# Six-layer stack: recurrent, memory, two mixtures, sparse and cross attention

A Trainium2 kernel in raw Bass, and a series of changes to it. Each change is traced through the code, then its result is given.

The kernel passes 8 sequences of 256 tokens through six layers, in 4 groups of 2 sequences, so that one group fills 512 token columns. The sync engine loads weights and activations, the tensor engine multiplies and transposes into the eight banks of `ps`, and the scalar and vector engines evacuate the banks and, with the gpsimd engine, do the elementwise work in shared SBUF buffers. Explicit semaphores, whose targets in the group loop are a fixed count per group times the group index plus an offset, order the engines, and `layer_done` rises by 6 per group. During `mixture_top2` of one group, the engines already begin the recurrent layer of the next group, in banks 5, 6 and 7, through `rec_shift`, `rec_project`, `rec_projected` and the calls that follow them.

## The inputs

The reference program's inputs, by name, type and shape:

~~~text
x: float32 [8, 256, 128]
ctx_1024: float32 [8, 512, 128]
L0_attn_ln_att_g: float32 [128]
L0_attn_ln_att_b: float32 [128]
L0_attn_ln_ffn_g: float32 [128]
L0_attn_ln_ffn_b: float32 [128]
L0_attn_att_time_decay: float32 [128]
L0_attn_att_time_first: float32 [128]
L0_attn_att_mix_k: float32 [128]
L0_attn_att_mix_v: float32 [128]
L0_attn_att_mix_r: float32 [128]
L0_attn_att_wk: float32 [128, 128]
L0_attn_att_wv: float32 [128, 128]
L0_attn_att_wr: float32 [128, 128]
L0_attn_att_wo: float32 [128, 128]
L0_attn_ffn_mix_k: float32 [128]
L0_attn_ffn_mix_r: float32 [128]
L0_attn_ffn_wk: float32 [128, 512]
L0_attn_ffn_wv: float32 [512, 128]
L0_attn_ffn_wr: float32 [128, 128]
L0_xattn_q_w: float32 [128, 128]
L0_xattn_k_w: float32 [128, 128]
L0_xattn_norm_w: float32 [128]
L0_xattn_gate_w: float32 [128, 128]
L0_xattn_gate_b: float32 [128]
L0_ffn_Wr: float32 [8, 128]
L0_ffn_W1: float32 [8, 128, 512]
L0_ffn_b1: float32 [8, 512]
L0_ffn_Wo: float32 [512, 128]
L0_ffn_bo: float32 [128]
L0_ffn_gamma: float32 [128]
L0_ffn_beta: float32 [128]
L1_attn_W_attn: float32 [128, 384]
L1_attn_b_attn: float32 [384]
L1_attn_W_proj: float32 [128, 128]
L1_attn_b_proj: float32 [128]
L1_xattn_Wq: float32 [1024, 128]
L1_xattn_bq: float32 [1024]
L1_xattn_Wk: float32 [1024, 128]
L1_xattn_bk: float32 [1024]
L1_xattn_Wv: float32 [1024, 128]
L1_xattn_bv: float32 [1024]
L1_xattn_Wo: float32 [128, 1024]
L1_ffn_Wr: float32 [128, 8]
L1_ffn_br: float32 [8]
L1_ffn_W1: float32 [8, 128, 512]
L1_ffn_b1: float32 [8, 512]
L1_ffn_W2: float32 [8, 512, 128]
L1_ffn_b2: float32 [8, 128]
~~~

## The kernel

This version passes the check below. Parts that the changes do not touch are left out, as marked.

~~~python
from contextlib import ExitStack
import concourse.bass as bass
from concourse import mybir
F32 = mybir.dt.float32
BF16 = mybir.dt.bfloat16
U32 = mybir.dt.uint32
ALU = mybir.AluOpType
ACT = mybir.ActivationFunctionType
AX = mybir.AxisListType
P = 128
D = 128
BATCH, SEQ, CTX = 8, 256, 512
GROUP = 2
ITERS = BATCH // GROUP
TOK = GROUP * SEQ
TT = TOK // P
QT = SEQ // P
KT = CTX // P
CT = GROUP * KT
LIN = 512
HT = LIN // P
E = 8
NH, HD = 16, 8
CB = 8
KW = CB + P
XH, DK = 16, 64
PAIRS = XH // 2
CAP = max(1, int(SEQ / E * 1.25))
SLOTS = E * CAP
SB = (SLOTS + P - 1) // P
MASKED = -1.0e30
R_LNG, R_LNB, R_FLNG, R_FLNB, R_DECAY, R_FIRST, R_MK, R_MV, R_MR, R_FMK, R_FMR, R_NORMW = range(12)
R_BATT = 12
R_BQ = 14
R_BK = R_BQ + PAIRS
R_BV = R_BK + PAIRS
R_B1 = R_BV + PAIRS
R_B2 = R_B1 + E * HT
N_COL = R_B2 + E
V_GATEB, V_BV, V_BO, V_BPROJ, V_GAMMA, V_BETA, V_NORMW = range(7)
V_BR = 7 * D
N_ROW = V_BR + E
# ... lines 43 to 52 left out
):
    with ExitStack() as stack:
        def sb(name, shape, dt=F32):
            return stack.enter_context(nc.sbuf_tensor(name, shape, dt))
        def semaphore(name):
            return stack.enter_context(nc.semaphore(name))
# ... lines 59 to 74 left out
        w1b = sb("w1b", [P, E, LIN])
        w2b = sb("w2b", [P, E, HT, D])
        col_rows = sb("col_rows", [N_COL, D])
        cols = sb("cols", [P, N_COL])
        decay_w = sb("decay_w", [P, 1])
        decay_e = sb("decay_e", [P, 1])
        bq_scaled = sb("bq_scaled", [P, PAIRS])
        battq_scaled = sb("battq_scaled", [P, 1])
        rows = sb("rows", [1, N_ROW])
        gamma_bc, beta_bc, normw_bc = (sb(n, [P, D]) for n in ("gamma_bc", "beta_bc", "normw_bc"))
        ident = sb("ident", [P, P])
        ident_bf = sb("ident_bf", [P, P], BF16)
        causal = sb("causal", [P, P], BF16)
        sparse = sb("sparse", [P, QT * KW], BF16)
        before = sb("before", [P, P], BF16)
        ones_bf = sb("ones_bf", [P, P], BF16)
        ones = sb("ones", [1, P])
        pick = sb("pick", [E, E, P], BF16)
        head_mask = sb("head_mask", [P, NH])
# ... lines 94 to 103 left out
            def __init__(self):
                self.at = 0
# ... lines 106 to 124 left out
        X = sb("X", [P, TT, D])
        Y = sb("Y", [P, TT, D])
        NHAT = sb("NHAT", [P, TT, D])
        XT = sb("XT", [P, TOK])
# ... lines 129 to 158 left out
        XE = big2[:, 0:2, :]
        qT, kT = sb("qT", [P, TOK]), sb("kT", [P, TOK])
        V = sb("V", [P, TT, D])
        Vs = sb("Vs", [CB, GROUP, D])
        qm = sparse_c(2, TOK)
        SP_ = sparse_c(2, TT, KW)
# ... lines 165 to 169 left out
        O = sb("O", [P, TT, D])
        OT = sb("OT", [P, TOK])
# ... lines 172 to 181 left out
        A = sb("A", [P, TT, E])
# ... lines 183 to 187 left out
        xb = mix_c(GROUP, SLOTS)
        hid = mix_c(2, HT, GROUP * CAP)
        yT = mix_c(GROUP, SLOTS)
        ySl = mix_c(GROUP, SB, D)
        def by_seq(view):
            return view.rearrange("p (b s) -> p b s", b=GROUP)
        def flat(view):
            return view[:, :, :].rearrange("p t d -> p (t d)")
        zk, zv, zr = by_seq(qT[:, :]), by_seq(kT[:, :]), by_seq(qpT[:, :])
        dT, kS, vS = by_seq(OT[:, :]), by_seq(nT[:, :]), by_seq(flat(V))
        rS, o_new, rec = by_seq(flat(O)), by_seq(flat(nTok)), by_seq(flat(alpha))
        ex = [by_seq(big[:, i, :]) for i in range(4)]
        b2v, bv_, t_num, t_den = (by_seq(big2[:, i, :]) for i in range(4))
        ps = stack.enter_context(nc.psum_tensor("ps", [P, 8, 512], F32))
        def bank(i):
            return ps[:, i, :]
        def tiles(i):
            return ps[:, i, :].rearrange("p (t d) -> p t d", t=TT)
        def seqs(i):
            return ps[:, i, :].rearrange("p (b s) -> p b s", b=GROUP)
        psf = ps[:, :, :].rearrange("p b n -> p (b n)")
        weights_loaded = semaphore("weights_loaded")
        consts_ready = semaphore("consts_ready")
        wT_ps = semaphore("wT_ps")
        wT_sb = semaphore("wT_sb")
        cols_ready = semaphore("cols_ready")
        x_loaded, ctx_loaded, out_stored = (semaphore(n) for n in ("x_loaded", "ctx_loaded", "out_stored"))
        RNS, LNS = 3, 6
        rvar_ready, rrstd_ready = semaphore("rvar_ready"), semaphore("rrstd_ready")
        var_ready, rstd_ready = semaphore("var_ready"), semaphore("rstd_ready")
        p_ready, tnum_ready = semaphore("p_ready"), semaphore("tnum_ready")
        xhat_ready, hT_ps, hT_ready = semaphore("xhat_ready"), semaphore("hT_ps"), semaphore("hT_ready")
        mix_ready, kvr_ps, kvr_ready = semaphore("mix_ready"), semaphore("kvr_ps"), semaphore("kvr_ready")
        wkv_arg, wkv_exp = semaphore("wkv_arg"), semaphore("wkv_exp")
        b2v_ready, bv_ready, wkv_ready = semaphore("b2v_ready"), semaphore("bv_ready"), semaphore("wkv_ready")
        att_ps = semaphore("att_ps")
        kf_ps, kf_relu, kf_ready = semaphore("kf_ps"), semaphore("kf_relu"), semaphore("kf_ready")
        rf_ps, rf_ready, ffn_ps = semaphore("rf_ps"), semaphore("rf_ready"), semaphore("ffn_ps")
        LAYERS = 6
        layer_done = semaphore("layer_done")
        xT_ps, xT_ready = semaphore("xT_ps"), semaphore("xT_ready")
        ctxT_ps, ctxT_ready = semaphore("ctxT_ps"), semaphore("ctxT_ready")
        ssq_ready, rms_ready, nhat_ready = semaphore("ssq_ready"), semaphore("rms_ready"), semaphore("nhat_ready")
        ntok_ready, nT_ps, nT_ready = semaphore("ntok_ready"), semaphore("nT_ps"), semaphore("nT_ready")
        gate_ps, alpha_ready = semaphore("gate_ps"), semaphore("alpha_ready")
        qp_ps, qp_ready = semaphore("qp_ps"), semaphore("qp_ready")
        lg_ps, lg_max, lg_exp = semaphore("lg_ps"), semaphore("lg_max"), semaphore("lg_exp")
        pT_ps, pT_ready, av_ps = semaphore("pT_ps"), semaphore("pT_ready"), semaphore("av_ps")
        route_ps, onehot_ready = semaphore("route_ps"), semaphore("onehot_ready")
        ohT_ps, ohT_ready = semaphore("ohT_ps"), semaphore("ohT_ready")
        pick_ps, xe_ready = semaphore("pick_ps"), semaphore("xe_ready")
        pre_ps, inter_ready, moe_ps = semaphore("pre_ps"), semaphore("inter_ready"), semaphore("moe_ps")
        qkv_ps, qk_ready, v_ready = semaphore("qkv_ps"), semaphore("qk_ready"), semaphore("v_ready")
        qm_ready, s_ps, s_max, s_exp = (semaphore(n) for n in ("qm_ready", "s_ps", "s_max", "s_exp"))
        sT_ps, sT_ready, sTs_ready = (semaphore(n) for n in ("sT_ps", "sT_ready", "sTs_ready"))
        so_ps, so_ready = semaphore("so_ps"), semaphore("so_ready")
        oT_ps, oT_ready, proj_ps = semaphore("oT_ps"), semaphore("oT_ready"), semaphore("proj_ps")
        NS = 2 * TT
        staged = semaphore("staged")
        q_ps, k_ps, vx_ps = semaphore("q_ps"), semaphore("k_ps"), semaphore("vx_ps")
        q_ready, k_ready = semaphore("q_ready"), semaphore("k_ready")
        vx_ready = semaphore("vx_ready")
        c_ps, c_max, c_exp = (semaphore(n) for n in ("c_ps", "c_max", "c_exp"))
        cT_ps, cT_even, cT_odd = semaphore("cT_ps"), semaphore("cT_even"), semaphore("cT_odd")
        o_ps, o_ready, ctT_ps, ctT_ready = (semaphore(n) for n in ("o_ps", "o_ready", "ctT_ps", "ctT_ready"))
        wo_ps, wo_added = semaphore("wo_ps"), semaphore("wo_added")
        r1_ps, e1_arg, e1_exp = semaphore("r1_ps"), semaphore("e1_arg"), semaphore("e1_exp")
        two_hot, pos_ps, disp_ready = semaphore("two_hot"), semaphore("pos_ps"), semaphore("disp_ready")
        comb_ready, combT_ps, combT_ready = semaphore("comb_ready"), semaphore("combT_ps"), semaphore("combT_ready")
        xb_ps, xb_ready = semaphore("xb_ps"), semaphore("xb_ready")
        hid_ps, hid_ready = semaphore("hid_ps"), semaphore("hid_ready")
        y_ps, y_ready = semaphore("y_ps"), semaphore("y_ready")
        ysl_ps, ysl_ready, comb_ps = semaphore("ysl_ps"), semaphore("ysl_ready"), semaphore("comb_ps")
        def one_row(v):
            return v.rearrange("(a n) -> a n", a=1)
        def half(w, n):
            return w.rearrange("(t p) n -> p t n", p=P)
        loads = [
            (wk[:, :], att_wk), (wv[:, :], att_wv), (wr[:, :], att_wr), (wo[:, :], att_wo),
            (fwk[:, :], ffn_wk), (fwv[:, :, :], half(ffn_wv, D)), (fwr[:, :], ffn_wr),
            (qw[:, :], q_w), (kw[:, :], k_w), (gw_raw[:, :], gate_w),
            (wr0_raw[:, :], m0_wr), (b1a[:, :], m0_b1), (wo0[:, :, :], half(m0_wo, D)),
            (wattn[:, :], a1_w), (wproj[:, :], a1_wp), (wr1[:, :], m1_wr),
            (xw_raw[:, 0, :, :], half(x1_wq, D)), (xw_raw[:, 1, :, :], half(x1_wk, D)),
            (xw_raw[:, 2, :, :], half(x1_wv, D)),
            (xw_raw[:, 3, :, :], x1_wo.rearrange("p (j f) -> p j f", f=P)),
            (w1a[:, :, :], m0_w1.rearrange("e c h -> c e h")),
            (w1b[:, :, :], m1_w1.rearrange("e c h -> c e h")),
        ] + [(w2b[:, e, :, :], half(m1_w2[e, :, :], D)) for e in range(E)]
        for row, v in ((R_LNG, ln_att_g), (R_LNB, ln_att_b), (R_FLNG, ln_ffn_g), (R_FLNB, ln_ffn_b),
                       (R_DECAY, time_decay), (R_FIRST, time_first), (R_MK, mix_k), (R_MV, mix_v),
                       (R_MR, mix_r), (R_FMK, ffn_mix_k), (R_FMR, ffn_mix_r), (R_NORMW, norm_w)):
            loads.append((col_rows[row:row + 1, :], one_row(v)))
        loads += [
            (col_rows[R_BATT:R_BATT + 2, :], a1_b[0:2 * D].rearrange("(j p) -> j p", p=P)),
            (col_rows[R_BQ:R_BQ + PAIRS, :], x1_bq.rearrange("(j p) -> j p", p=P)),
            (col_rows[R_BK:R_BK + PAIRS, :], x1_bk.rearrange("(j p) -> j p", p=P)),
            (col_rows[R_BV:R_BV + PAIRS, :], x1_bv.rearrange("(j p) -> j p", p=P)),
            (col_rows[R_B1:R_B1 + E * HT, :], m1_b1.rearrange("e (h p) -> (e h) p", p=P)),
            (col_rows[R_B2:R_B2 + E, :], m1_b2),
        ]
        for i, v in enumerate((gate_b, a1_b[2 * D:3 * D], m0_bo, a1_bp, m0_gamma, m0_beta, norm_w)):
            loads.append((rows[0:1, i * D:(i + 1) * D], one_row(v)))
        loads.append((rows[0:1, V_BR:V_BR + E], one_row(m1_br)))
        def row_of(i):
            return rows[0:1, i * D:(i + 1) * D]
        def col(i):
            return cols[:, i:i + 1]
        weight_turns = []
        for w in range(4):
            for g in range(0, PAIRS, 4):
                weight_turns.append(([xw_raw[:, w, g + i, :] for i in range(4)], xwT[:, w, g:g + 4, :]))
        weight_turns.append(([gw_raw[:, :]], gwT[:, :]))
        weight_turns.append(([wr0_raw[:, :]], wr0T[:, :]))
        weight_turns.append(([col_rows[:, :]], cols[:, :]))
        N_TURNS = len(weight_turns)
        N_SETUP = N_TURNS + 4
# ... lines 305 to 313 left out
        def _(sp):
            def load_x(it):
                sp.dma_start(X0[:, :, :], at(x_v, it)).then_inc(x_loaded, 16)
            def load_ctx(it):
                sp.dma_start(ctx[:, :, :], at(ctx_v, it)).then_inc(ctx_loaded, 16)
            def store(it):
                sp.wait_ge(layer_done, it * LAYERS + LAYERS)
                sp.dma_start(at(out_v, it), Y[:, :, :]).then_inc(out_stored, 16)
            load_x(0)
            for dst, src in loads:
                sp.dma_start(dst, src).then_inc(weights_loaded, 16)
            load_ctx(0)
            with sp.Fori(0, ITERS - 1) as it:
# ... lines 327 to 334 left out
        def _(pe):
# ... lines 336 to 339 left out
            def turn_x(it, n, layers):
                pe.wait_ge(layer_done, it * LAYERS + layers)
                turn(X, 0).then_inc(xT_ps, 1)
                pe.wait_ge(xT_ready, it * 5 + n)
            def token_major(b, lhs, w, row=None):
                for t in range(TT):
                    o = ps[:, b, t * D:(t + 1) * D]
                    if row is not None:
                        pe.matmul(o, ones[0:1, :], row, start=True, stop=False)
                    last = pe.matmul(o, lhs[:, t * P:(t + 1) * P], w, start=row is None, stop=True)
                return last
            pe.wait_ge(consts_ready, 1)
            pe.wait_ge(weights_loaded, 16 * len(loads))
            for n, (srcs, _) in enumerate(weight_turns):
                if n >= 8:
# ... lines 355 to 370 left out
            def rec_turn(n, k):
                pe.wait_ge(xhat_ready, n * 2 + k)
                turn(NHAT, 5).then_inc(hT_ps, 1)
            def rec_project(n):
                for i, (z, w, b) in enumerate(((zk, wk, 6), (zv, wv, 7), (zr, wr, 5))):
                    pe.wait_ge(mix_ready, n * 5 + i + 1)
                    pe.matmul(bank(b), w[:, :], z[:, :, :], start=True, stop=True).then_inc(kvr_ps, 1)
            def rec_attend(n):
                pe.wait_ge(wkv_ready, n + 1)
                token_major(6, rec[:, :, :].rearrange("p b s -> p (b s)"), wo[:, :]).then_inc(att_ps, 1)
            def rec_feed(n):
                pe.wait_ge(mix_ready, n * 5 + 4)
                for h, b in enumerate((6, 7, 5, 6)):
                    if h == 3:
                        pe.wait_ge(kf_relu, n * HT + 1)
                    pe.matmul(bank(b), fwk[:, h * P:(h + 1) * P], zk[:, :, :], start=True, stop=True)\
                        .then_inc(kf_ps, 1)
                pe.wait_ge(mix_ready, n * 5 + 5)
                pe.wait_ge(kf_relu, n * HT + 2)
                token_major(7, zr[:, :, :].rearrange("p b s -> p (b s)"), fwr[:, :]).then_inc(rf_ps, 1)
                pe.wait_ge(kf_ready, n * HT + HT)
                for t in range(TT):
                    for h in range(HT):
                        last = pe.matmul(ps[:, 5, t * D:(t + 1) * D], big2[:, h, t * P:(t + 1) * P],
                                         fwv[:, h, :], start=(h == 0), stop=(h == HT - 1))
                last.then_inc(ffn_ps, 1)
            def recurrent(n):
                rec_turn(n, 1)
                rec_project(n)
                rec_attend(n)
                rec_turn(n, 2)
                rec_feed(n)
            def memory(it):
                pe.wait_ge(layer_done, it * LAYERS + 1)
                pe.wait_ge(ctx_loaded, it * 16 + 16)
                for g in range(2):
                    for i in range(4):
                        last = pe.transpose(ps[:, 6 + g, i * P:(i + 1) * P], ctx[:, 4 * g + i, :], ident[:, :])
                    last.then_inc(ctxT_ps, 1)
                turn_x(it, 1, 1)
                token_major(2, XT, gwT[:, :], row_of(V_GATEB)).then_inc(gate_ps, 1)
                pe.wait_ge(nhat_ready, it + 1)
                turn(NHAT, 1).then_inc(nT_ps, 1)
                pe.wait_ge(nT_ready, it + 1)
                pe.matmul(bank(3), qk_fold[:, :], nT[:, :], start=True, stop=True).then_inc(qp_ps, 1)
                pe.wait_ge(ctxT_ready, it * 2 + 2)
                pe.wait_ge(qp_ready, it + 1)
                pe.wait_ge(alpha_ready, it + 1)
                def logits(t):
                    b, tq, base = t // QT, t % QT, 2 * (t % 2)
                    nk = (tq + 1) * P
                    q = qpT[:, t * P:(t + 1) * P]
                    pe.matmul(bank(base), q, ctxT[:, b * CTX:(b + 1) * CTX], start=True, stop=True)
                    k0 = b * SEQ + nk - P
                    if tq:
                        pe.matmul(ps[:, base + 1, 0:nk - P], q, nT[:, b * SEQ:k0], start=True, stop=True)
                    pe.matmul(ps[:, base + 1, nk - P:nk], ident_bf[:, :], causal[:, :], start=True, stop=False)
                    pe.matmul(ps[:, base + 1, nk - P:nk], q, nT[:, k0:k0 + P], start=False, stop=True)\
                        .then_inc(lg_ps, 1)
                def turn_probs(t):
                    pe.wait_ge(lg_exp, it * TT + t + 1)
                    for k in range(KT + t % QT + 1):
                        last = pe.transpose(psf[:, 4 * 512 + k * P:4 * 512 + (k + 1) * P],
                                            prob[:, t % 2, k * P:(k + 1) * P], ident[:, :])
                    last.then_inc(pT_ps, 1)
                def values(t):
                    b, tq = t // QT, t % QT
                    if t == 0:
                        pe.wait_ge(ntok_ready, it + 1)
                    pe.wait_ge(pT_ready, it * TT + t + 1)
                    n = KT + tq + 1
                    for k in range(n):
                        v = ctx[:, b * KT + k, :] if k < KT else nTok[:, b * QT + k - KT, :]
                        last = pe.matmul(ps[:, 6, t * D:(t + 1) * D], probT[:, 0, k * P:(k + 1) * P], v,
                                         start=(k == 0), stop=(k == n - 1))
                    return last
                logits(0)
                logits(1)
                for t in range(TT):
                    turn_probs(t)
                    if t + 2 < TT:
                        logits(t + 2)
                    last = values(t)
                last.then_inc(av_ps, 1)
            def mixture_top1(it):
# ... lines 456 to 463 left out
                last.then_inc(ohT_ps, 1)
                pe.wait_ge(ohT_ready, it * 2 + 2)
                def pick_rows(e):
                    pe.matmul(bank(3 + e % 2), pick[:, e, :], ohT_bf[:, :], start=True, stop=True)\
                        .then_inc(pick_ps, 1)
                acc = (5, 6, 7, 0)
                pick_rows(0)
                pick_rows(1)
                for e in range(E):
                    pe.wait_ge(xe_ready, it * E + e + 1)
                    for h in range(HT):
                        pe.matmul(bank(acc[h]), w1a[:, e, h * P:(h + 1) * P], XE[:, e % 2, :],
                                  start=(e == 0), stop=False)
                        if e == E - 1:
                            pe.matmul(bank(acc[h]), b1a[:, h * P:(h + 1) * P], ohT[:, :], start=False, stop=True)\
                                .then_inc(pre_ps, 1)
                    if e + 2 < E:
                        pick_rows(e + 2)
                pe.wait_ge(inter_ready, it * HT + HT)
                for t in range(TT):
                    o = ps[:, 1, t * D:(t + 1) * D]
                    pe.matmul(o, ones[0:1, :], row_of(V_BO), start=True, stop=False)
                    for h in range(HT):
                        last = pe.matmul(o, big[:, h, t * P:(t + 1) * P], wo0[:, h, :], start=False, stop=(h == HT - 1))
                last.then_inc(moe_ps, 1)
            def sparse_attention(it):
                turn_x(it, 3, 3)
                pe.matmul(bank(1), wattn[:, 0:D], XT[:, :], start=True, stop=True).then_inc(qkv_ps, 1)
                pe.matmul(bank(2), wattn[:, D:2 * D], XT[:, :], start=True, stop=True).then_inc(qkv_ps, 1)
                token_major(3, XT, wattn[:, 2 * D:3 * D], row_of(V_BV)).then_inc(qkv_ps, 1)
                for b in range(GROUP):
                    o = ps[0:CB, 4, b * D:(b + 1) * D]
                    pe.matmul(o, ones[0:1, 0:CB], row_of(V_BV), start=True, stop=False)
                    last = pe.matmul(o, XT[:, b * SEQ + P - CB:b * SEQ + P], wattn[:, 2 * D:3 * D],
                                     start=False, stop=True)
# ... lines 499 to 550 left out
                pe.wait_ge(oT_ready, it + 1)
                token_major(1, OT, wproj[:, :], row_of(V_BPROJ)).then_inc(proj_ps, 1)
            def cross_attention(it):
                turn_x(it, 4, 4)
                def project_q(j, b):
                    pe.wait_ge(staged, it * PAIRS + j + 1)
                    pe.matmul(bank(b), wq_s[:, :], XT[:, :], start=True, stop=True).then_inc(q_ps, 1)
# ... lines 558 to 593 left out
                def turn_context(j):
                    pe.wait_ge(o_ready, it * PAIRS + j + 1)
                    turn(Cx, 6).then_inc(ctT_ps, 1)
# ... lines 597 to 602 left out
                def between_steps(j, s, first, more):
# ... lines 604 to 619 left out
                    if s == 6 and more:
                        pe.wait_ge(k_ready, it * (2 * PAIRS) + 2 * j + 4)
                        project_v(j + 1, 7, 1)
                def pair(j, u, first=False, more=True):
                    for s in range(NS):
                        turn_probs(j, s)
# ... lines 626 to 647 left out
            def mixture_top2(it, more=True):
# ... lines 649 to 657 left out
                for t in range(TT):
                    o = ps[:, 2, t * E:(t + 1) * E]
                    if t % QT:
                        pe.matmul(o, ones_bf[:, :], A_bf[:, t - 1, :], start=True, stop=False)
                    last = pe.matmul(o, before[:, :], A_bf[:, t, :], start=(t % QT == 0), stop=True)
                last.then_inc(pos_ps, 1)
                if more:
                    rec_project(it + 1)
                pe.wait_ge(disp_ready, it + 1)
                for b in range(GROUP):
                    for tq in range(QT):
# ... lines 669 to 675 left out
                        n = min(P, SLOTS - k * P)
                        last = pe.transpose(ps[0:n, k, t * P:(t + 1) * P], comb[:, t, k * P:k * P + n], ident[:, :])
                last.then_inc(combT_ps, 1)
                pe.wait_ge(xb_ready, it * GROUP + GROUP)
                pe.wait_ge(combT_ready, it + 1)
                W = GROUP * CAP
                def up(e):
                    for h in range(HT):
                        last = pe.matmul(ps[:, e % 2, h * W:(h + 1) * W], w1b[:, e, h * P:(h + 1) * P],
                                         xb[:, :, e * CAP:(e + 1) * CAP], start=True, stop=True)
# ... lines 686 to 728 left out
        def _(act):
            def copy(dst, src):
                return act.activation(dst, src, ACT.Copy)
# ... lines 732 to 741 left out
            def x_turned(it, n):
                act.wait_ge(xT_ps, it * 5 + n)
                copy(XT[:, :], bank(0)).then_inc(xT_ready, 1)
            def rec_turned(n, k, scale, shift):
                act.wait_ge(hT_ps, n * 2 + k)
                act.activation(hT[:, :, 1:SEQ + 1], seqs(5), ACT.Identity, bias=col(shift), scale=col(scale))\
                    .then_inc(hT_ready, 1)
            def rec_projected(n):
                for i, (dst, b) in enumerate(((kS, 6), (vS, 7))):
                    act.wait_ge(kvr_ps, n * 3 + i + 1)
                    copy(dst[:, :, :], seqs(b)).then_inc(kvr_ready, 1)
            def rec_exp(n, i):
                act.wait_ge(wkv_arg, n * 4 + i + 1)
                act.activation(ex[i][:, :, :], ex[i][:, :, :], ACT.Exp).then_inc(wkv_exp, 1)
            def rec_receptance(n):
                act.wait_ge(kvr_ps, n * 3 + 3)
                act.activation(rS[:, :, :], seqs(5), ACT.Sigmoid).then_inc(kvr_ready, 1)
            def rec_rectify(n):
                for h, b in enumerate((6, 7, 5, 6)):
                    act.wait_ge(kf_ps, n * HT + h + 1)
                    act.activation(big[:, h, :], bank(b), ACT.Relu).then_inc(kf_relu, 1)
                act.wait_ge(rf_ps, n + 1)
                act.activation(rf[:, :, :], tiles(7), ACT.Sigmoid).then_inc(rf_ready, 1)
            def recurrent(n):
                rec_turned(n, 1, R_LNG, R_LNB)
                rec_projected(n)
                for i in range(4):
                    rec_exp(n, i)
                rec_receptance(n)
                rec_turned(n, 2, R_FLNG, R_FLNB)
                rec_rectify(n)
            def memory(it):
                act.wait_ge(layer_done, it * LAYERS + 1)
                for t in range(TT):
                    if t:
                        act.drain()
                    last = act.activation(junk[:, :], X[:, t, :], ACT.Square, scale=float(D) ** -0.5,
                                          accum_out=ssq[:, t:t + 1])
                last.then_inc(ssq_ready, 1)
                for g in range(2):
                    act.wait_ge(ctxT_ps, it * 2 + g + 1)
                    copy(ctxT[:, g * 512:(g + 1) * 512], bank(6 + g)).then_inc(ctxT_ready, 1)
                x_turned(it, 1)
                act.wait_ge(nT_ps, it + 1)
                act.activation(nT[:, :], bank(1), ACT.Identity, scale=col(R_NORMW)).then_inc(nT_ready, 1)
                act.wait_ge(gate_ps, it + 1)
                act.activation(alpha[:, :, :], tiles(2), ACT.Sigmoid).then_inc(alpha_ready, 1)
                act.wait_ge(qp_ps, it + 1)
                act.activation(qpT[:, :], bank(3), ACT.Copy, scale=float(D) ** -0.5).then_inc(qp_ready, 1)
                def exps(t):
                    n = CTX + (t % QT + 1) * P
                    act.wait_ge(lg_max, it * TT + t + 1)
                    lo = 2 * (t % 2) * 512
                    act.activation(prob[:, t % 2, 0:n], psf[:, lo:lo + n], ACT.Exp, bias=nmax[:, t:t + 1],
                                   accum_out=rsum[:, 0, t:t + 1]).then_inc(lg_exp, 1)
                exps(0)
                exps(1)
                for t in range(TT):
                    n = CTX + (t % QT + 1) * P
                    act.wait_ge(pT_ps, it * TT + t + 1)
                    copy(probT[:, 0, 0:n], psf[:, 4 * 512:4 * 512 + n]).then_inc(pT_ready, 1)
                    if t + 2 < TT:
                        exps(t + 2)
            def mixture_top1(it):
                x_turned(it, 2)
                act.wait_ge(ohT_ps, it + 1)
                copy(ohT_bf[:, :], ps[0:E, 2, :]).then_inc(ohT_ready, 1)
                copy(ohT[:, :], ps[0:E, 2, :]).then_inc(ohT_ready, 1)
                for h, b in enumerate((5, 6, 7, 0)):
                    act.wait_ge(pre_ps, it * HT + h + 1)
                    act.activation(big[:, h, :], bank(b), ACT.Gelu).then_inc(inter_ready, 1)
            def sparse_attention(it):
                x_turned(it, 3)
# ... lines 815 to 845 left out
            def cross_attention(it):
# ... lines 847 to 862 left out
                def context(j):
                    act.wait_ge(ctT_ps, it * PAIRS + j + 1)
                    act.wait_ge(cols_ready, 5)
                    act.activation(CTs[:, :], bank(6), ACT.Identity, bias=cols[:, bass.ds(R_BV + j, 1)])\
                        .then_inc(ctT_ready, 1)
                def pair(j, u, first=False, more=True):
                    for s in range(NS):
                        if s + 1 < NS:
# ... lines 871 to 889 left out
                with act.Fori(0, PAIRS // 2 - 1) as jj:
                    pair(2 * jj + 1, 1)
                    pair(2 * jj + 2, 0)
                pair(PAIRS - 1, 1, more=False)
                context(PAIRS - 1)
            def mixture_top2(it, more=True):
                x_turned(it, 5)
                if more:
                    rec_turned(it + 1, 1, R_LNG, R_LNB)
                act.wait_ge(e1_arg, it + 1)
                act.activation(ex1[:, :, :], ex1[:, :, :], ACT.Exp).then_inc(e1_exp, 1)
                if more:
                    rec_projected(it + 1)
                for b in range(GROUP):
                    act.wait_ge(xb_ps, it * GROUP + b + 1)
                    copy(xb[:, b, :], ps[:, 3 + b, 0:SLOTS]).then_inc(xb_ready, 1)
                act.wait_ge(combT_ps, it + 1)
                for k in range(SB):
                    n = min(P, SLOTS - k * P)
                    last = copy(combT[0:n, k, :], ps[0:n, k, :])
                last.then_inc(combT_ready, 1)
                W = GROUP * CAP
                def relu(e):
                    act.wait_ge(hid_ps, it * E + e + 1)
                    for h in range(HT):
                        last = act.activation(hid[:, e % 2, h, :], ps[:, e % 2, h * W:(h + 1) * W], ACT.Relu,
                                              bias=col(R_B1 + e * HT + h))
                    last.then_inc(hid_ready, 1)
                relu(0)
                for e in range(E):
                    if e + 1 < E:
                        relu(e + 1)
                    if more and e < 4:
                        rec_exp(it + 1, e)
                    if more and e == 4:
                        rec_receptance(it + 1)
                    act.wait_ge(y_ps, it * E + e + 1)
                    act.activation(yT[:, :, e * CAP:(e + 1) * CAP],
                                   ps[:, 2 + e % 2, 0:W].rearrange("p (b c) -> p b c", b=GROUP),
# ... lines 929 to 949 left out
        def _(pool):
# ... lines 951 to 965 left out
            def select(m, op, fill, base, pattern, cm):
                pool.affine_select(out=m, in_=m, compare_op=op, fill=fill, base=base, pattern=pattern,
                                   channel_multiplier=cm)
# ... lines 969 to 993 left out
            def rec_numerator(n):
                pool.wait_ge(wkv_exp, n * 4 + 2)
                pool.tensor_tensor(b2v[:, :, :], ex[1][:, :, :], vS[:, :, :], ALU.mult).then_inc(b2v_ready, 1)
                pool.wait_ge(wkv_exp, n * 4 + 4)
                pool.tensor_tensor(bv_[:, :, :], ex[3][:, :, :], vS[:, :, :], ALU.mult)
                pool.wait_ge(p_ready, n + 1)
                pool.tensor_tensor(t_num[:, :, :], ex[2][:, :, :], p_num[:, :, 0:SEQ], ALU.mult)
                pool.drain()
                pool.tensor_tensor(t_num[:, :, :], t_num[:, :, :], bv_[:, :, :], ALU.add)
                pool.drain()
                pool.wait_ge(kvr_ready, n * 3 + 3)
                pool.tensor_tensor(t_num[:, :, :], t_num[:, :, :], rS[:, :, :], ALU.mult).then_inc(tnum_ready, 1)
            variance = mv[:, :, 1:2].rearrange("p t o -> p (t o)")
            def stage(it, j):
                pool.tensor_copy(wq_s[:, :], xwT[:, 0, bass.ds(j, 1), :])
                pool.tensor_copy(wk_s[:, :], xwT[:, 1, bass.ds(j, 1), :])
                pool.drain().then_inc(staged, 1)
            pool.wait_ge(wT_sb, N_SETUP)
            pool.wait_ge(cols_ready, 5)
            def group(it, more=True):
                pool.wait_ge(ssq_ready, it + 1)
                pool.tensor_tensor(vare[:, :], ssq[:, :], eps_rms[:, :], ALU.add)
                pool.drain()
                pool.tensor_tensor(rstd[:, :], vare[:, :], neg_half[:, :], ALU.pow).then_inc(rms_ready, 1)
# ... lines 1018 to 1045 left out
        def _(dve):
# ... lines 1047 to 1080 left out
            dve.wait_ge(cols_ready, 1)
            dve.tensor_scalar(decay_w[:, :], decay_e[:, :], -1.0, None, ALU.mult).then_inc(cols_ready, 1)
            dve.tensor_scalar(bq_scaled[:, :], cols[:, R_BQ:R_BQ + PAIRS], float(DK) ** -0.5, None, ALU.mult)\
                .then_inc(cols_ready, 1)
            dve.tensor_scalar(battq_scaled[:, :], col(R_BATT), float(HD) ** -0.5, None, ALU.mult)\
                .then_inc(cols_ready, 1)
            dve.drain()
            dve.tensor_scalar(w_bc[:, :], w_bc[:, :], decay_w[:, 0:1], None, ALU.add).then_inc(cols_ready, 1)
            dve.drain()
            def rec_first_norm(n):
                dve.wait_ge(x_loaded, n * 16 + 16)
                rec_norm(n, 1, X0, NHAT).then_inc(xhat_ready, 1)
            def rec_shift(n):
                dve.wait_ge(hT_ready, n * 2 + 1)
                token_shift(((zk, R_MK), (zv, R_MV), (zr, R_MR)))
            def rec_exponents(n):
                dve.wait_ge(kvr_ready, n * 3 + 1)
                for b in range(GROUP):
                    dve.tensor_tensor_scan(o_max[:, b, 1:SEQ + 1], w_bc[:, :], kS[:, b, :], -1e38, ALU.add, ALU.max)
                dve.drain()
                for b in range(GROUP):
                    last = dve.scalar_tensor_tensor(out=ex[0][:, b, :], in0=o_max[:, b, 0:SEQ], scalar=decay_w[:, 0:1],
                                                    in1=o_max[:, b, 1:SEQ + 1], op0=ALU.add, op1=ALU.subtract)
                last.then_inc(wkv_arg, 1)
                dve.tensor_tensor(ex[1][:, :, :], kS[:, :, :], o_max[:, :, 1:SEQ + 1], ALU.subtract)\
                    .then_inc(wkv_arg, 1)
                for b in range(GROUP):
                    dve.scalar_tensor_tensor(out=o_new[:, b, :], in0=kS[:, b, :], scalar=col(R_FIRST),
                                             in1=o_max[:, b, 0:SEQ], op0=ALU.add, op1=ALU.max)
                dve.drain()
                dve.tensor_tensor(ex[2][:, :, :], o_max[:, :, 0:SEQ], o_new[:, :, :], ALU.subtract)\
                    .then_inc(wkv_arg, 1)
                dve.scalar_tensor_tensor(out=ex[3][:, :, :], in0=kS[:, :, :], scalar=col(R_FIRST), in1=o_new[:, :, :],
                                         op0=ALU.add, op1=ALU.subtract).then_inc(wkv_arg, 1)
            def rec_wkv(n):
                dve.wait_ge(wkv_exp, n * 4 + 2)
                for b in range(GROUP):
                    dve.tensor_tensor_scan(q_den[:, b, 1:SEQ + 1], ex[0][:, b, :], ex[1][:, b, :], 0.0, ALU.mult, ALU.add)
                dve.wait_ge(b2v_ready, n + 1)
                for b in range(GROUP):
                    last = dve.tensor_tensor_scan(p_num[:, b, 1:SEQ + 1], ex[0][:, b, :], b2v[:, b, :], 0.0,
                                                  ALU.mult, ALU.add)
                last.then_inc(p_ready, 1)
                dve.drain()
                dve.wait_ge(wkv_exp, n * 4 + 4)
                dve.tensor_tensor(t_den[:, :, :], ex[2][:, :, :], q_den[:, :, 0:SEQ], ALU.mult)
                dve.drain()
                dve.tensor_tensor(t_den[:, :, :], t_den[:, :, :], ex[3][:, :, :], ALU.add)
                dve.drain()
                dve.reciprocal(rec[:, :, :], t_den[:, :, :])
                dve.drain()
                dve.wait_ge(tnum_ready, n + 1)
                dve.tensor_tensor(rec[:, :, :], rec[:, :, :], t_num[:, :, :], ALU.mult).then_inc(wkv_ready, 1)
            def rec_second_norm(n):
                dve.wait_ge(att_ps, n + 1)
                dve.tensor_tensor(X1[:, :, :], X0[:, :, :], tiles(6), ALU.add)
                dve.drain()
                rec_norm(n, 2, X1, NHAT).then_inc(xhat_ready, 1)
            def rec_feed(n):
                dve.wait_ge(hT_ready, n * 2 + 2)
                token_shift(((zk, R_FMK), (zr, R_FMR)))
                for h in range(HT):
                    dve.wait_ge(kf_relu, n * HT + h + 1)
                    dve.tensor_tensor(big2[:, h, :], big[:, h, :], big[:, h, :], ALU.mult).then_inc(kf_ready, 1)
                dve.tensor_tensor(X1[:, :, :], X1[:, :, :], X0[:, :, :], ALU.add)
                dve.wait_ge(rf_ready, n + 1)
# ... lines 1147 to 1159 left out
            def memory(it):
                dve.wait_ge(rms_ready, it + 1)
                for t in range(TT):
                    last = dve.tensor_scalar(NHAT[:, t, :], X[:, t, :], rstd[:, t:t + 1], None, ALU.mult)
                last.then_inc(nhat_ready, 1)
                for t in range(TT):
                    n, lo = CTX + (t % QT + 1) * P, 2 * (t % 2) * 512
                    dve.wait_ge(lg_ps, it * TT + t + 1)
                    dve.tensor_reduce(nmax[:, t:t + 1], psf[:, lo:lo + n], AX.X, ALU.max, negate=True)\
                        .then_inc(lg_max, 1)
                dve.wait_ge(lg_exp, it * TT + TT)
                dve.reciprocal(rinv[:, 0:TT], rsum[:, 0, 0:TT])
                dve.drain()
                dve.wait_ge(av_ps, it + 1)
                dve.wait_ge(out_stored, it * 16 + 1)
                for t in range(TT):
                    dve.scalar_tensor_tensor(out=Y[:, t, :], in0=ps[:, 6, t * D:(t + 1) * D], scalar=rinv[:, t:t + 1],
                                             in1=X[:, t, :], op0=ALU.mult, op1=ALU.subtract)
                dve.drain()
                dve.wait_ge(alpha_ready, it + 1)
                dve.tensor_tensor(Y[:, :, :], Y[:, :, :], alpha[:, :, :], ALU.mult)
                dve.drain()
                dve.scalar_tensor_tensor(out=Y[:, :, :], in0=X[:, :, :], scalar=2.0, in1=Y[:, :, :],
                                         op0=ALU.mult, op1=ALU.add)
                dve.drain()
                layer_norm(it, 1, Y, X).then_inc(layer_done, 1)
            def mixture_top1(it):
# ... lines 1187 to 1201 left out
                for e in range(E):
                    dve.wait_ge(pick_ps, it * E + e + 1)
                    dve.tensor_tensor(XE[:, e % 2, :], XT[:, :], bank(3 + e % 2), ALU.mult).then_inc(xe_ready, 1)
                dve.wait_ge(moe_ps, it + 1)
                dve.tensor_tensor(Y[:, :, :], X[:, :, :], tiles(1), ALU.add)
# ... lines 1207 to 1266 left out
            def cross_attention(it):
# ... lines 1268 to 1284 left out
                def add_projected(j, b):
                    dve.wait_ge(wo_ps, it * PAIRS + j + 1)
                    dve.tensor_tensor(X1[:, :, :], X1[:, :, :], tiles(b), ALU.add).then_inc(wo_added, 1)
                def pair(j, u, first=False, more=True):
                    for s in range(NS):
                        if s == 0 and not first:
# ... lines 1291 to 1321 left out
            def mixture_top2(it, more=True):
# ... lines 1323 to 1340 left out
                dve.drain()
                dve.tensor_tensor(A[:, :, :], A[:, :, :], onehot[:, :, :], ALU.add)
                dve.drain()
                dve.tensor_copy(A_bf[:, :, :], A[:, :, :]).then_inc(two_hot, 1)
                dve.wait_ge(e1_exp, it + 1)
                dve.tensor_reduce(esum[:, :], ex1[:, :, :], AX.X, ALU.add)
                dve.drain()
                dve.reciprocal(einv[:, :], esum[:, :])
                dve.drain()
                dve.tensor_tensor(ex1[:, :, :], ex1[:, :, :], einv[:, :].unsqueeze(2).to_broadcast([P, TT, E]), ALU.mult)
                if more:
                    rec_shift(it + 1)
                dve.wait_ge(pos_ps, it + 1)
                dve.scalar_tensor_tensor(out=posA[:, :, :], in0=ps[:, 2, 0:TT * E].rearrange("p (t e) -> p t e", t=TT),
                                         scalar=1.0, in1=A[:, :, :], op0=ALU.add, op1=ALU.mult)
                dve.drain()
                def slots(m, t):
                    return m[:, t, :].rearrange("p (e c) -> p e c", e=E)
                def per_expert(m, t):
                    return m[:, t, :].unsqueeze(2).to_broadcast([P, E, CAP])
# ... lines 1361 to 1365 left out
                for t in range(TT):
                    last = dve.tensor_tensor(slots(comb, t), slots(disp, t), per_expert(ex1, t), ALU.mult)
                last.then_inc(comb_ready, 1)
                if more:
                    rec_exponents(it + 1)
                    rec_wkv(it + 1)
                    rec_second_norm(it + 1)
                dve.wait_ge(comb_ps, it + 1)
                dve.tensor_tensor(Y[:, :, :], X[:, :, :], tiles(4), ALU.add)
                dve.drain()
                layer_norm(it, 6, Y, Y).then_inc(layer_done, 1)
# ... lines 1377 to 1388 left out
_INS = [
# ... lines 1390 to 1399 left out
def kernel(**inputs):
# ... lines 1401 to 1406 left out
    for name in _INS:
        a = _np.ascontiguousarray(inputs[name])
        arrays[f"in_{name}_dram"] = a
        args.append(nc.dram_tensor(f"in_{name}_dram", a.shape, _mybir.dt.from_np(a.dtype), kind="ExternalInput").ap())
    out = nc.dram_tensor("out_0_dram", (BATCH, SEQ, D), F32, kind="ExternalOutput").ap()
# ... lines 1412 to 1415 left out
~~~

## The check

Each version is built for the chip and then run in the instruction-level simulator with its race detector on. The run must end, and the outputs must be finite and agree with the reference within bounds. A version can fail by a data race (a PSUM bank conflict among them), a semaphore race, a deadlock, NaN or inf, wrong values, a read of memory that it has not written, or a refusal by the build. The simulator fills memory that was never written with NaN and refuses most reads of bytes that still belong to an earlier tile.

## Change 1, to the kernel above

~~~diff
--- before.py
+++ after.py
@@ -274,17 +274,20 @@
             (w1a[:, :, :], m0_w1.rearrange("e c h -> c e h")),
             (w1b[:, :, :], m1_w1.rearrange("e c h -> c e h")),
         ] + [(w2b[:, e, :, :], half(m1_w2[e, :, :], D)) for e in range(E)]
+        rec_loads = []
         for row, v in ((R_LNG, ln_att_g), (R_LNB, ln_att_b), (R_FLNG, ln_ffn_g), (R_FLNB, ln_ffn_b),
                        (R_DECAY, time_decay), (R_FIRST, time_first), (R_MK, mix_k), (R_MV, mix_v),
                        (R_MR, mix_r), (R_FMK, ffn_mix_k), (R_FMR, ffn_mix_r), (R_NORMW, norm_w)):
-            loads.append((col_rows[row:row + 1, :], one_row(v)))
-        loads += [
+            rec_loads.append((col_rows[row:row + 1, :], one_row(v)))
+        rec_loads += [
             (col_rows[R_BATT:R_BATT + 2, :], a1_b[0:2 * D].rearrange("(j p) -> j p", p=P)),
             (col_rows[R_BQ:R_BQ + PAIRS, :], x1_bq.rearrange("(j p) -> j p", p=P)),
             (col_rows[R_BK:R_BK + PAIRS, :], x1_bk.rearrange("(j p) -> j p", p=P)),
             (col_rows[R_BV:R_BV + PAIRS, :], x1_bv.rearrange("(j p) -> j p", p=P)),
             (col_rows[R_B1:R_B1 + E * HT, :], m1_b1.rearrange("e (h p) -> (e h) p", p=P)),
             (col_rows[R_B2:R_B2 + E, :], m1_b2),
+            (wk[:, :], att_wk), (wv[:, :], att_wv), (wr[:, :], att_wr), (wo[:, :], att_wo),
+            (fwk[:, :], ffn_wk), (fwv[:, :, :], half(ffn_wv, D)), (fwr[:, :], ffn_wr),
         ]
         for i, v in enumerate((gate_b, a1_b[2 * D:3 * D], m0_bo, a1_bp, m0_gamma, m0_beta, norm_w)):
             loads.append((rows[0:1, i * D:(i + 1) * D], one_row(v)))
@@ -661,8 +664,6 @@
                         pe.matmul(o, ones_bf[:, :], A_bf[:, t - 1, :], start=True, stop=False)
                     last = pe.matmul(o, before[:, :], A_bf[:, t, :], start=(t % QT == 0), stop=True)
                 last.then_inc(pos_ps, 1)
-                if more:
-                    rec_project(it + 1)
                 pe.wait_ge(disp_ready, it + 1)
                 for b in range(GROUP):
                     for tq in range(QT):
@@ -676,6 +677,8 @@
                         n = min(P, SLOTS - k * P)
                         last = pe.transpose(ps[0:n, k, t * P:(t + 1) * P], comb[:, t, k * P:k * P + n], ident[:, :])
                 last.then_inc(combT_ps, 1)
+                if more:
+                    rec_project(it + 1)
                 pe.wait_ge(xb_ready, it * GROUP + GROUP)
                 pe.wait_ge(combT_ready, it + 1)
                 W = GROUP * CAP
@@ -898,8 +901,6 @@
                     rec_turned(it + 1, 1, R_LNG, R_LNB)
                 act.wait_ge(e1_arg, it + 1)
                 act.activation(ex1[:, :, :], ex1[:, :, :], ACT.Exp).then_inc(e1_exp, 1)
-                if more:
-                    rec_projected(it + 1)
                 for b in range(GROUP):
                     act.wait_ge(xb_ps, it * GROUP + b + 1)
                     copy(xb[:, b, :], ps[:, 3 + b, 0:SLOTS]).then_inc(xb_ready, 1)
@@ -908,6 +909,8 @@
                     n = min(P, SLOTS - k * P)
                     last = copy(combT[0:n, k, :], ps[0:n, k, :])
                 last.then_inc(combT_ready, 1)
+                if more:
+                    rec_projected(it + 1)
                 W = GROUP * CAP
                 def relu(e):
                     act.wait_ge(hid_ps, it * E + e + 1)
@@ -1348,8 +1351,6 @@
                 dve.reciprocal(einv[:, :], esum[:, :])
                 dve.drain()
                 dve.tensor_tensor(ex1[:, :, :], ex1[:, :, :], einv[:, :].unsqueeze(2).to_broadcast([P, TT, E]), ALU.mult)
-                if more:
-                    rec_shift(it + 1)
                 dve.wait_ge(pos_ps, it + 1)
                 dve.scalar_tensor_tensor(out=posA[:, :, :], in0=ps[:, 2, 0:TT * E].rearrange("p (t e) -> p t e", t=TT),
                                          scalar=1.0, in1=A[:, :, :], op0=ALU.add, op1=ALU.mult)
@@ -1367,6 +1368,7 @@
                     last = dve.tensor_tensor(slots(comb, t), slots(disp, t), per_expert(ex1, t), ALU.mult)
                 last.then_inc(comb_ready, 1)
                 if more:
+                    rec_shift(it + 1)
                     rec_exponents(it + 1)
                     rec_wkv(it + 1)
                     rec_second_norm(it + 1)
~~~

The change moves the `col_rows` loads from `loads` into a new list `rec_loads`, adds copies of the recurrent weight loads to it, and places `rec_project`, `rec_projected` and `rec_shift` later in `mixture_top2`. Two things are to be checked: whether every transfer in `rec_loads` is issued and awaited before its destination is read, and whether the waits of the moved calls can all be met in the new order.

The sync engine issues its weight transfers from `for dst, src in loads:`, and the diff fills `rec_loads` without adding a line that walks it. The seven weights from `wk` to `fwr` still stand at the head of `loads`, so they are written. The 12 single rows and 6 blocks that make up all 78 rows of `col_rows` are now in `rec_loads` alone. `loads` falls from 56 entries to 38, and `pe.wait_ge(weights_loaded, 16 * len(loads))` falls with it to 608, so the wait is met without them.

The last of the 11 weight turns is `([col_rows[:, :]], cols[:, :])`. It carries 78 rows of 128 unwritten values through PSUM, so every element it puts into `ps` is NaN, before any recurrent projection.

At the second place, `rec_project` waits on `mix_ready` from `rec_shift`, issued after `comb_ready`. The scalar engine gives `xb_ready` and `combT_ready` before `rec_projected` waits on `kvr_ps`. No circle forms there; the missing transfers decide, during setup.

Verdict: it produces NaN or inf.

Result: the version produced NaN or inf.

~~~text
NonfiniteError: ps has 9984 nan elements, 100%
~~~

## Change 2, to the kernel above

~~~diff
--- before.py
+++ after.py
@@ -467,24 +467,26 @@
                     pe.matmul(bank(3 + e % 2), pick[:, e, :], ohT_bf[:, :], start=True, stop=True)\
                         .then_inc(pick_ps, 1)
                 acc = (5, 6, 7, 0)
+                pe.wait_ge(ohT_ready, it * 2 + 1)
                 pick_rows(0)
                 pick_rows(1)
+                pe.wait_ge(ohT_ready, it * 2 + 2)
+                for h in range(HT):
+                    pe.matmul(bank(acc[h]), b1a[:, h * P:(h + 1) * P], ohT[:, :], start=True, stop=False)
                 for e in range(E):
                     pe.wait_ge(xe_ready, it * E + e + 1)
                     for h in range(HT):
-                        pe.matmul(bank(acc[h]), w1a[:, e, h * P:(h + 1) * P], XE[:, e % 2, :],
-                                  start=(e == 0), stop=False)
+                        last = pe.matmul(bank(acc[h]), w1a[:, e, h * P:(h + 1) * P], XE[:, e % 2, :],
+                                         start=False, stop=(e == E - 1))
                         if e == E - 1:
-                            pe.matmul(bank(acc[h]), b1a[:, h * P:(h + 1) * P], ohT[:, :], start=False, stop=True)\
-                                .then_inc(pre_ps, 1)
+                            last.then_inc(pre_ps, 1)
                     if e + 2 < E:
                         pick_rows(e + 2)
                 pe.wait_ge(inter_ready, it * HT + HT)
                 for t in range(TT):
                     o = ps[:, 1, t * D:(t + 1) * D]
-                    pe.matmul(o, ones[0:1, :], row_of(V_BO), start=True, stop=False)
                     for h in range(HT):
-                        last = pe.matmul(o, big[:, h, t * P:(t + 1) * P], wo0[:, h, :], start=False, stop=(h == HT - 1))
+                        last = pe.matmul(o, big[:, h, t * P:(t + 1) * P], wo0[:, h, :], start=(h == 0), stop=(h == HT - 1))
                 last.then_inc(moe_ps, 1)
             def sparse_attention(it):
                 turn_x(it, 3, 3)
@@ -661,8 +663,6 @@
                         pe.matmul(o, ones_bf[:, :], A_bf[:, t - 1, :], start=True, stop=False)
                     last = pe.matmul(o, before[:, :], A_bf[:, t, :], start=(t % QT == 0), stop=True)
                 last.then_inc(pos_ps, 1)
-                if more:
-                    rec_project(it + 1)
                 pe.wait_ge(disp_ready, it + 1)
                 for b in range(GROUP):
                     for tq in range(QT):
@@ -676,6 +676,8 @@
                         n = min(P, SLOTS - k * P)
                         last = pe.transpose(ps[0:n, k, t * P:(t + 1) * P], comb[:, t, k * P:k * P + n], ident[:, :])
                 last.then_inc(combT_ps, 1)
+                if more:
+                    rec_project(it + 1)
                 pe.wait_ge(xb_ready, it * GROUP + GROUP)
                 pe.wait_ge(combT_ready, it + 1)
                 W = GROUP * CAP
@@ -898,8 +900,6 @@
                     rec_turned(it + 1, 1, R_LNG, R_LNB)
                 act.wait_ge(e1_arg, it + 1)
                 act.activation(ex1[:, :, :], ex1[:, :, :], ACT.Exp).then_inc(e1_exp, 1)
-                if more:
-                    rec_projected(it + 1)
                 for b in range(GROUP):
                     act.wait_ge(xb_ps, it * GROUP + b + 1)
                     copy(xb[:, b, :], ps[:, 3 + b, 0:SLOTS]).then_inc(xb_ready, 1)
@@ -908,6 +908,8 @@
                     n = min(P, SLOTS - k * P)
                     last = copy(combT[0:n, k, :], ps[0:n, k, :])
                 last.then_inc(combT_ready, 1)
+                if more:
+                    rec_projected(it + 1)
                 W = GROUP * CAP
                 def relu(e):
                     act.wait_ge(hid_ps, it * E + e + 1)
@@ -1348,8 +1350,6 @@
                 dve.reciprocal(einv[:, :], esum[:, :])
                 dve.drain()
                 dve.tensor_tensor(ex1[:, :, :], ex1[:, :, :], einv[:, :].unsqueeze(2).to_broadcast([P, TT, E]), ALU.mult)
-                if more:
-                    rec_shift(it + 1)
                 dve.wait_ge(pos_ps, it + 1)
                 dve.scalar_tensor_tensor(out=posA[:, :, :], in0=ps[:, 2, 0:TT * E].rearrange("p (t e) -> p t e", t=TT),
                                          scalar=1.0, in1=A[:, :, :], op0=ALU.add, op1=ALU.mult)
@@ -1367,6 +1367,7 @@
                     last = dve.tensor_tensor(slots(comb, t), slots(disp, t), per_expert(ex1, t), ALU.mult)
                 last.then_inc(comb_ready, 1)
                 if more:
+                    rec_shift(it + 1)
                     rec_exponents(it + 1)
                     rec_wkv(it + 1)
                     rec_second_norm(it + 1)
~~~

The change starts the `mixture_top1` accumulations with the `b1a` matmul, drops the `row_of(V_BO)` matmul, and places `rec_project`, `rec_projected` and `rec_shift` later in `mixture_top2`. Two things are to be checked: whether banks 5, 6, 7 and 0 are free when the `b1a` matmuls open their groups, and whether the bias `m0_bo` still enters the sum written to `Y`.

In `memory` the tensor engine awaits `lg_exp` for the reads of banks 0 to 3, `pT_ready` for banks 4 and 5, and `ctxT_ready` for banks 6 and 7. The vector engine reads the later sums in bank 6 before `layer_norm(it, 1, Y, X)` writes the `X` that routing starts from. Bank 0 is then copied by `x_turned(it, 2)`, whose counterpart `turn_x` ends in a wait on `xT_ready`. Banks 5, 6, 7 and 0 are therefore free when `b1a` opens them with `start=True`, and the eight `w1a` matmuls add to it: the same nine terms in another order.

The sum for `Y` is built in bank 1. Its first term was `pe.matmul(o, ones[0:1, :], row_of(V_BO), start=True, stop=False)`, and the diff deletes it; only the four `wo0` terms remain. `m0_bo` is still loaded into `rows`, but the diff adds no other reader of it. `dve.tensor_tensor(Y[:, :, :], X[:, :, :], tiles(1), ALU.add)` is unchanged, so `Y` lacks the bias at every token of all four groups, and the layers behind it compute from wrong values.

Verdict: it gives wrong values.

Result: the version gave wrong values.

~~~text
output 0 (8, 256, 128): relative error 1.598e-01 (under 2e-2 is asked for); farthest at (2, 55, 28): 1.2769696712493896 for -1.3072326183319092
~~~

## Change 3, to the kernel above

~~~diff
--- before.py
+++ after.py
@@ -195,7 +195,7 @@
             return view[:, :, :].rearrange("p t d -> p (t d)")
         zk, zv, zr = by_seq(qT[:, :]), by_seq(kT[:, :]), by_seq(qpT[:, :])
         dT, kS, vS = by_seq(OT[:, :]), by_seq(nT[:, :]), by_seq(flat(V))
-        rS, o_new, rec = by_seq(flat(O)), by_seq(flat(nTok)), by_seq(flat(alpha))
+        rE, o_new, rec = by_seq(flat(O)), by_seq(flat(nTok)), by_seq(flat(alpha))
         ex = [by_seq(big[:, i, :]) for i in range(4)]
         b2v, bv_, t_num, t_den = (by_seq(big2[:, i, :]) for i in range(4))
         ps = stack.enter_context(nc.psum_tensor("ps", [P, 8, 512], F32))
@@ -753,9 +753,6 @@
             def rec_exp(n, i):
                 act.wait_ge(wkv_arg, n * 4 + i + 1)
                 act.activation(ex[i][:, :, :], ex[i][:, :, :], ACT.Exp).then_inc(wkv_exp, 1)
-            def rec_receptance(n):
-                act.wait_ge(kvr_ps, n * 3 + 3)
-                act.activation(rS[:, :, :], seqs(5), ACT.Sigmoid).then_inc(kvr_ready, 1)
             def rec_rectify(n):
                 for h, b in enumerate((6, 7, 5, 6)):
                     act.wait_ge(kf_ps, n * HT + h + 1)
@@ -767,7 +764,6 @@
                 rec_projected(n)
                 for i in range(4):
                     rec_exp(n, i)
-                rec_receptance(n)
                 rec_turned(n, 2, R_FLNG, R_FLNB)
                 rec_rectify(n)
             def memory(it):
@@ -921,8 +917,6 @@
                         relu(e + 1)
                     if more and e < 4:
                         rec_exp(it + 1, e)
-                    if more and e == 4:
-                        rec_receptance(it + 1)
                     act.wait_ge(y_ps, it * E + e + 1)
                     act.activation(yT[:, :, e * CAP:(e + 1) * CAP],
                                    ps[:, 2 + e % 2, 0:W].rearrange("p (b c) -> p b c", b=GROUP),
@@ -999,10 +993,7 @@
                 pool.wait_ge(p_ready, n + 1)
                 pool.tensor_tensor(t_num[:, :, :], ex[2][:, :, :], p_num[:, :, 0:SEQ], ALU.mult)
                 pool.drain()
-                pool.tensor_tensor(t_num[:, :, :], t_num[:, :, :], bv_[:, :, :], ALU.add)
-                pool.drain()
-                pool.wait_ge(kvr_ready, n * 3 + 3)
-                pool.tensor_tensor(t_num[:, :, :], t_num[:, :, :], rS[:, :, :], ALU.mult).then_inc(tnum_ready, 1)
+                pool.tensor_tensor(t_num[:, :, :], t_num[:, :, :], bv_[:, :, :], ALU.add).then_inc(tnum_ready, 1)
             variance = mv[:, :, 1:2].rearrange("p t o -> p (t o)")
             def stage(it, j):
                 pool.tensor_copy(wq_s[:, :], xwT[:, 0, bass.ds(j, 1), :])
@@ -1126,6 +1117,10 @@
                 dve.tensor_tensor(t_den[:, :, :], ex[2][:, :, :], q_den[:, :, 0:SEQ], ALU.mult)
                 dve.drain()
                 dve.tensor_tensor(t_den[:, :, :], t_den[:, :, :], ex[3][:, :, :], ALU.add)
+                dve.drain()
+                dve.wait_ge(kvr_ready, n * 3 + 3)
+                dve.scalar_tensor_tensor(out=t_den[:, :, :], in0=rE[:, :, :], scalar=1.0, in1=t_den[:, :, :],
+                                         op0=ALU.add, op1=ALU.mult)
                 dve.drain()
                 dve.reciprocal(rec[:, :, :], t_den[:, :, :])
                 dve.drain()
~~~

The change renames `rS` to `rE`, removes `rec_receptance` and the multiplication by `rS`, and multiplies `t_den` by `rE` plus one in `rec_wkv`. Two things are to be checked: whether `rE` is written with the exponential that makes the new quotient equal the sigmoid-gated one, and whether `kvr_ready` reaches `n * 3 + 3` for the wait in `rec_wkv`.

`rE` is a view of `O`, the buffer that `act.activation(rS[:, :, :], seqs(5), ACT.Sigmoid)` filled. The new quotient equals the gated one if `rE` holds the exponential of minus the receptance. The diff deletes that writer and adds no other. The read stands behind `dve.wait_ge(kvr_ready, n * 3 + 3)`, so the wait is reached first.

`kvr_ready` rose three times per group: twice in `rec_projected`, for `kS` and `vS`, and once in `rec_receptance`. With that function gone, group 0 supplies 2, and the vector engine in `rec_wkv(0)` asks for 3.

It stops before the reciprocal, so `wkv_ready` stays 0. The tensor engine waits for 1 in `rec_attend(0)` and does not reach `rec_turn(0, 2)`, so `hT_ps` stays 1. The scalar engine, after its four `rec_exp` calls, waits for 2 in `rec_turned(0, 2, R_FLNG, R_FLNB)`. The `rec_projected(1)` that would raise `kvr_ready` again stands behind this wait, in `mixture_top2`. The circle is closed.

Verdict: it deadlocks.

Result: the version deadlocked.

~~~text
DeadlockException: Deadlock detected!
simulate(): machine quiescent with 49 timeline(s) still parked — deadlock:
  core 0 I-209: parked on DeviceAcquire { device: Engine { engine: PE, component: WAIT_STAGE }, role: OTHER, parts: DeviceParts { mask: 65535, mode: 0 } }
  core 0 I-209: parked on SemWait { wait: SyncWait { sync_type: semaphore, id: 124, ant_name: Some("wkv_ready"), wait_mode: sem_ge_imm, wait_value: Some(1), wait_reg: None }, receive_overhead_ns: 29 }
  core 0 I-210: parked on DeviceAcquire { device: Engine { engine: PE, component: WAIT_STAGE }, role: OTHER, parts: DeviceParts { mask: 65535, mode: 0 } }
  core 0 I-211: parked on DeviceAcquire { device: Engine { engine: PE, component: WAIT_STAGE }, role: OTHER, parts: DeviceParts { mask: 65535, mode: 0 } }
[cut]
~~~

## Change 4, to the kernel above

~~~diff
--- before.py
+++ after.py
@@ -661,8 +661,6 @@
                         pe.matmul(o, ones_bf[:, :], A_bf[:, t - 1, :], start=True, stop=False)
                     last = pe.matmul(o, before[:, :], A_bf[:, t, :], start=(t % QT == 0), stop=True)
                 last.then_inc(pos_ps, 1)
-                if more:
-                    rec_project(it + 1)
                 pe.wait_ge(disp_ready, it + 1)
                 for b in range(GROUP):
                     for tq in range(QT):
@@ -676,6 +674,8 @@
                         n = min(P, SLOTS - k * P)
                         last = pe.transpose(ps[0:n, k, t * P:(t + 1) * P], comb[:, t, k * P:k * P + n], ident[:, :])
                 last.then_inc(combT_ps, 1)
+                if more:
+                    rec_project(it + 1)
                 pe.wait_ge(xb_ready, it * GROUP + GROUP)
                 pe.wait_ge(combT_ready, it + 1)
                 W = GROUP * CAP
@@ -898,8 +898,6 @@
                     rec_turned(it + 1, 1, R_LNG, R_LNB)
                 act.wait_ge(e1_arg, it + 1)
                 act.activation(ex1[:, :, :], ex1[:, :, :], ACT.Exp).then_inc(e1_exp, 1)
-                if more:
-                    rec_projected(it + 1)
                 for b in range(GROUP):
                     act.wait_ge(xb_ps, it * GROUP + b + 1)
                     copy(xb[:, b, :], ps[:, 3 + b, 0:SLOTS]).then_inc(xb_ready, 1)
@@ -908,6 +906,8 @@
                     n = min(P, SLOTS - k * P)
                     last = copy(combT[0:n, k, :], ps[0:n, k, :])
                 last.then_inc(combT_ready, 1)
+                if more:
+                    rec_projected(it + 1)
                 W = GROUP * CAP
                 def relu(e):
                     act.wait_ge(hid_ps, it * E + e + 1)
@@ -1348,8 +1348,6 @@
                 dve.reciprocal(einv[:, :], esum[:, :])
                 dve.drain()
                 dve.tensor_tensor(ex1[:, :, :], ex1[:, :, :], einv[:, :].unsqueeze(2).to_broadcast([P, TT, E]), ALU.mult)
-                if more:
-                    rec_shift(it + 1)
                 dve.wait_ge(pos_ps, it + 1)
                 dve.scalar_tensor_tensor(out=posA[:, :, :], in0=ps[:, 2, 0:TT * E].rearrange("p (t e) -> p t e", t=TT),
                                          scalar=1.0, in1=A[:, :, :], op0=ALU.add, op1=ALU.mult)
@@ -1367,6 +1365,7 @@
                     last = dve.tensor_tensor(slots(comb, t), slots(disp, t), per_expert(ex1, t), ALU.mult)
                 last.then_inc(comb_ready, 1)
                 if more:
+                    rec_shift(it + 1)
                     rec_exponents(it + 1)
                     rec_wkv(it + 1)
                     rec_second_norm(it + 1)
~~~

The change places `rec_project` after the `comb` transposes, `rec_projected` after the `combT` copies, and `rec_shift` after the `comb` multiplications in `mixture_top2`. Two things are to be checked: whether the waits on `mix_ready`, `kvr_ps`, `xb_ready` and `combT_ready` can all be met in the new order, and whether banks 5, 6 and 7 and `zk`, `zv` and `zr` are free of other use there.

`rec_project(it + 1)` now stands between the `combT_ps` increment and the waits on `xb_ready` and `combT_ready`. It needs `mix_ready` from `rec_shift`, which the vector engine issues right after `comb_ready`. `rec_shift` waits on `hT_ready`, given by `rec_turned(it + 1, 1, R_LNG, R_LNB)` ahead of the exponential behind `e1_exp`. The scalar copies of `xb` and `combT` need `xb_ps` and `combT_ps`, from work ahead of `rec_project`, and `rec_projected` follows them. So `kvr_ps` needs neither `xb_ready` nor `combT_ready`, and they do not need `kvr_ps`: no circle forms.

The projections write banks 6, 7 and 5. With `SB` equal to 3, the crossed transposes write banks 0 to 2, and the `xb` copies read banks 3 and 4. Bank 5 last held the turned `NHAT`, whose read gives `hT_ready`, which `mix_ready` follows. Banks 6 and 7 are written later on the tensor queue than before, so the earlier readers that were ordered before those writes stay before them.

`zk`, `zv` and `zr` are views of `qT`, `kT` and `qpT`. Their writes move later on one queue, so every reader that was ordered before them stays before them, and `rec_project` reads each behind its own `mix_ready` count. Both places hold.

Verdict: it passes the check.

Result: the version passed the check.

## Change 5, to the kernel above

~~~diff
--- before.py
+++ after.py
@@ -382,11 +382,11 @@
                 pe.wait_ge(mix_ready, n * 5 + 4)
                 for h, b in enumerate((6, 7, 5, 6)):
                     if h == 3:
-                        pe.wait_ge(kf_relu, n * HT + 1)
+                        pe.wait_ge(kf_ready, n * HT + 1)
                     pe.matmul(bank(b), fwk[:, h * P:(h + 1) * P], zk[:, :, :], start=True, stop=True)\
                         .then_inc(kf_ps, 1)
                 pe.wait_ge(mix_ready, n * 5 + 5)
-                pe.wait_ge(kf_relu, n * HT + 2)
+                pe.wait_ge(kf_ready, n * HT + 2)
                 token_major(7, zr[:, :, :].rearrange("p b s -> p (b s)"), fwr[:, :]).then_inc(rf_ps, 1)
                 pe.wait_ge(kf_ready, n * HT + HT)
                 for t in range(TT):
~~~

The change makes the two `kf_relu` waits in the tensor engine's `rec_feed` wait on `kf_ready` at the same counts. Two things are to be checked: whether those `kf_ready` counts imply that the Relu reads of banks 6 and 7 have finished before the banks are rewritten, and whether the vector engine can reach these `kf_ready` increments without needing a matmul that stands behind the waits.

`dve.wait_ge(kf_relu, n * HT + h + 1)` stands before each square in the vector engine's `rec_feed`, and each square raises `kf_ready` once. The Relu calls take banks 6, 7, 5 and 6 in turn and each raises `kf_relu` on completion; the Trainium skill's page "PSUM — Partial Sum Buffer" states that the ScalarE and VectorE queues are strict FIFO. So `kf_ready` at `n * HT + 1` implies that the first Relu has read bank 6, and `n * HT + 2` that the second has read bank 7. The matmul for `h == 3` and the `fwr` product overwrite those banks only after that.

The first wait stands before the fourth `fwk` matmul, when three with their `kf_ps` increments are already issued. Square 0 needs Relu 0, and square 1 needs Relu 1; these need `kf_ps` at `n * HT + 1` and `n * HT + 2`, both ahead of the wait. The vector engine's `token_shift` before the squares starts from `hT_ready` at `n * 2 + 2`, which the scalar engine gives before `rec_rectify`. No matmul behind either wait is needed, so both counts arrive.

Verdict: it passes the check.

Result: the version passed the check.
